# A change to a kernel

A Trainium2 kernel in raw Bass. Each change is traced through the code before it is run; then its result is given, and at the end why.

## The inputs

From the reference program:

~~~python
kernel_name = 'mk_gnn_preln_d2_gnn_r16_6fbc54'
~~~

The reference program's inputs, by name, type and shape:

~~~text
x: float32 [6250, 64]
src: int32 [200000]
dst: int32 [200000]
edge_attr_16: float32 [200000, 16]
L0_gnn_Wl1: float32 [64, 64]
L0_gnn_Wr1: float32 [64, 64]
L0_gnn_a1: float32 [4, 16]
L0_gnn_b1: float32 [64]
L0_gnn_Wl2: float32 [64, 64]
L0_gnn_Wr2: float32 [64, 64]
L0_gnn_a2: float32 [4, 16]
L0_gnn_b2: float32 [64]
L0_gnn_Wl3: float32 [64, 64]
L0_gnn_Wr3: float32 [64, 64]
L0_gnn_a3: float32 [4, 16]
L0_gnn_b3: float32 [64]
L1_gnn_W_edge: float32 [64, 16]
L1_gnn_b_edge: float32 [64]
L1_gnn_W1: float32 [64, 64]
L1_gnn_b1: float32 [64]
L1_gnn_gamma: float32 [64]
L1_gnn_beta: float32 [64]
L1_gnn_W2: float32 [64, 64]
L1_gnn_b2: float32 [64]
~~~

## The kernel

This version passes the check below. Parts that the changes do not touch are left out, as marked.

~~~python
from contextlib import ExitStack
import numpy as np
import concourse.bass as bass
from concourse import mybir
ALU = mybir.AluOpType
ACT = mybir.ActivationFunctionType
AX = mybir.AxisListType
F32 = mybir.dt.float32
BF16 = mybir.dt.bfloat16
F32R = mybir.dt.float32r
I16 = mybir.dt.int16
I32 = mybir.dt.int32
P = 128
N, C, H, O = 6250, 64, 4, 16
E, KE = 200000, 16
LAYERS = 3
G = 16
J = 1568
TURNS = J // G
# ... lines 20 to 29 stand in the diff
GB = 7
GROUPS = B // GB
EC = tuple(n * P for n in FETCHED)
HOT = tuple(GB * n for n in EC)
ECX, HOTX = max(EC), max(HOT)
PARTS = 2
# ... lines 36 to 41 left out
V = H * HO
TW = C + H
# ... lines 44 to 52 left out
def build(nc, t):
    with ExitStack() as ctx:
        def sb(name, shape, dt=F32):
            return ctx.enter_context(nc.sbuf_tensor("sb_" + name, shape, dt))
        def sem(name):
            return ctx.enter_context(nc.semaphore(name))
        def two(name):
            return [sem(f"{name}{k}") for k in range(2)]
        xl_table = nc.dram_tensor("xl_table", (NB, TW), F32, kind="Internal").ap()
        xr_table = nc.dram_tensor("xr_table", (NB, C), F32, kind="Internal").ap()
        marks = nc.dram_tensor("marks", (EP + NB, C), F32, kind="Internal").ap()
# ... lines 64 to 71 stand in the diff
        x = sb("x", [P, B, C])
# ... lines 73 to 90 left out
        XL = hot_f[1][:, 0:B * TW].rearrange("p (b r) -> p b r", b=B)
# ... lines 92 to 96 left out
        at = PARTS * B * TW
        staged, staged_code = [], []
# ... lines 99 to 103 left out
        left = wide[:, at:at + GB * TW]
        at += GB * TW
        attr = wide[:, at:at + 4 * P].rearrange("p (k e) -> p k e", k=2)
        assert at + 4 * P <= 2 * NB + 256
# ... lines 108 to 114 stand in the diff
        wa = sb("wa", [C, LAYERS, C])
# ... lines 116 to 150 left out
        xl = sb("xl", [P, 2, G, TW])
        mark = sb("mark", [P, 2, G, C])
# ... lines 153 to 158 left out
        lr = sb("lr", [P, G, C])
# ... lines 160 to 162 left out
        v_in = sb("v_in", [P, V, G1])
# ... lines 164 to 177 stand in the diff
        v_denom = v_turn[:, C:V, :]
        v_lin = v_in[:, 0:C, :]
# ... lines 180 to 182 left out
        pG = ctx.enter_context(nc.psum_tensor("pG", [P, MOST, 512], F32))
        pT, pP = pG[:, 0:2, :], pG[:, 2:4, :]
        pB = ctx.enter_context(nc.psum_tensor("pB", [P, 1536], F32))
        xr = pB[:, 0:C * G].rearrange("p (c g) -> p c g", g=G)
        at = C * G
# ... lines 188 to 197 left out
        at = V
# ... lines 199 to 228 left out
        s_code, s_hot, s_wide = two("code_in"), two("one_hot_built"), two("one_hot_widened")
        s_hot_out, s_hot_in = two("one_hot_stored"), two("one_hot_in")
        s_pg, s_sel, s_rows = two("pe_gathered"), two("rows_selected"), two("rows_copied")
        s_parts = sem("xl_parts_ready")
        s_part_steps, s_pick, s_mask = sem("dve_part_steps"), sem("dve_pick_steps"), sem("pick_masks_ready")
        s_idx, s_mark, s_xl = two("idx_in"), two("mark_in"), two("xl_gathered")
        s_passed = sem("waits_passed")
        s_xr_carried, s_xr_begun = sem("xr_carried"), sem("xr_begun")
        s_same, s_xrin, s_xr, s_added = sem("same_spread"), sem("xr_row_turned"), sem("xr_scanned"), sem("s_added")
# ... lines 238 to 260 left out
        def chain(eng, signal, base=0):
# ... lines 262 to 265 left out
            def last():
# ... lines 267 to 272 stand in the diff
            sp.dma_start(dst_i, t["dst_edges"]).then_inc(s_dst, 16)
# ... lines 274 to 280 left out
            sp.dma_start(lane_no[:, :], t["lane_no"].partition_broadcast(P)).then_inc(s_const, 16)
            sp.dma_start(w_gat[:, :, 0:C], t["w_left"]).then_inc(s_weights, 16)
            sp.dma_start(w_gat[:, :, TW:WW], t["w_right"]).then_inc(s_weights, 16)
            sp.dma_start(a_all[:, :], t["a_rows"].partition_broadcast(P)).then_inc(s_weights, 16)
            sp.dma_start(pe_src, t["src_pe_places"]).then_inc(s_src, 16)
            sp.dma_start(pe_src_r, t["src_pe_edges"]).then_inc(s_src, 16)
            sp.wait_ge(s_zero, 1)
            zeros = node_rows.rearrange("p b c -> p (b c)")
            with sp.Fori(0, J * C // (B * C)) as i:
                sp.dma_start(marks_runs[:, bass.ds(i * (B * C), B * C)], zeros[:, 0:B * C]).then_inc(s_filled, 16)
            sp.dma_start(b_all[:, :], t["b_rows"].partition_broadcast(P)).then_inc(s_late, 16)
# ... lines 292 to 294 left out
            sp.dma_start(be_all[:, :], t["b_edge"].partition_broadcast(P)).then_inc(s_late, 16)
            sp.dma_start(b2_all[:, :], t["b2"].partition_broadcast(P)).then_inc(s_late, 16)
# ... lines 297 to 300 left out
            for part in range(3):
# ... lines 302 to 310 stand in the diff
                sp.dma_start(idx[:, k, :], t["src_edges"][:, k * G:(k + 1) * G]).then_inc(s_idx[k], 16)
            def load_mark(turn, k):
                sp.dma_start(mark[:, k].rearrange("p g c -> p (g c)"),
# ... lines 314 to 328 stand in the diff
                sp.dma_start(state_runs[:, bass.ds(turn * (G * ROW), G * ROW)],
                             turn_out[:, k].rearrange("p g r -> p (g r)")).then_inc(s_stored[k], 16)
# ... lines 331 to 358 stand in the diff
                    sp.dma_start(mark[:, k].rearrange("p g c -> p (g c)"),
                                 marks_runs[:, k * (G * C):(k + 1) * (G * C)]).then_inc(s_mark[k], 16)
            tables_out(0)
            for k in range(2):
                sp.wait_ge(s_hot[k], 1)
# ... lines 364 to 412 stand in the diff
                sp.dma_start(xl_table.rearrange("(p b) c -> p b c", p=P)[:, sl, :], XL[:, sl, :]).then_inc(s_tab_l, 16)
            for k in range(2):
# ... lines 415 to 424 stand in the diff
            for g in range(GROUPS):
# ... lines 426 to 430 left out
        def _(pool):
# ... lines 432 to 443 left out
            def turn_gathers(use, k, blocks):
                pool.wait_ge(s_used[k], use)
                pool.wait_ge(s_idx[k], (use + 1) * 16)
                pool.sem_inc(s_passed, 1)
                for j in blocks:
                    gather(xl[:, k, j, :], xl_table, idx[:, k, j:j + 1]).then_inc(s_xl[k], 16)
            with pool.Fori(0, LAYERS) as l:
# ... lines 451 to 455 left out
                pool.wait_ge(s_tab_r, (l + 1) * (16 * GROUPS))
# ... lines 457 to 463 stand in the diff
                pool.wait_ge(s_stored[1], (l + 1) * (16 * PAIRS))
# ... lines 465 to 479 left out
        def share(k, q):
            lo, hi = SHARES[k][q]
# ... lines 482 to 487 left out
        def _(pe):
# ... lines 489 to 494 left out
            def pe_gather(copied, q, k, n=TW):
                pe.wait_ge(s_rows[q], copied)
                pe.sem_inc(s_passed, 1)
                if q and n == TW:
                    pe.wait_ge(s_pg[0], copied + 1)
                    pe.sem_inc(s_passed, 1)
                lo, hi, bank = share(k, q)
                for a in range(lo, hi):
                    for m in range(GB):
                        for part in range(PARTS):
                            rows = xl_part[part][:, m * GB * TW:(m + 1) * GB * TW].rearrange("p (b c) -> p b c", b=GB)
                            product = pe.matmul(pG[:, bank + a - lo, 0:GB * n], hot[k][:, m, a * P:(a + 1) * P], rows[:, :, 0:n],
                                                start=(m == 0 and part == 0), stop=(m == GB - 1 and part == PARTS - 1))
                product.then_inc(s_pg[q], 1)
# ... lines 509 to 516 left out
            def attention_layer(l, first):
# ... lines 518 to 533 left out
                if first:
                    pe.wait_ge(s_rank, 1)
                    pe.matmul(pB[:, 512:513], next_lane[:, :], ranks_f[:, 0, B - 1:B], start=True, stop=True).then_inc(s_rank, 1)
                    pe.wait_ge(s_fix_map, 1)
# ... lines 538 to 549 stand in the diff
                pe.transpose(pT[0:V, 0, P:2 * P], fin_m[:].rearrange("p o h -> p (o h)"), ident[:, :]).then_inc(s_finT, 1)
# ... lines 551 to 561 left out
            pe.wait_ge(s_parts, (LAYERS + 1) * GROUPS)
# ... lines 563 to 571 stand in the diff
                    for q in range(2):
                        for half in range(2):
                            rows = slice(half * 64, half * 64 + 64)
# ... lines 575 to 583 stand in the diff
# ... lines 584 to 612 left out
        def _(act):
            def copy(out, in_):
                return act.activation(out, in_, ACT.Copy)
# ... lines 616 to 622 left out
# ... lines 623 to 633 stand in the diff
                act.wait_ge(s_xr, scanned)
                copy(same_c[:, :, 1:G], same[:, bass.ds(turn, 1), 2:G1].to_broadcast([P, C, G - 1])).then_inc(s_same, 1)
            def spread_neg(turn):
# ... lines 637 to 643 stand in the diff
                act.wait_ge(s_pg[q], used)
                act.sem_inc(s_passed, 1)
                lo, hi, bank = share(k, q)
                copy(hot[k][:, :, lo * P:hi * P], staged[k][:, :, lo * P:hi * P]).then_inc(s_wide[q], 1)
            def widen_both(ready, filled, used, k, n=TW):
# ... lines 649 to 665 stand in the diff
            def hand_out_first(first_done, k):
                act.wait_ge(s_first_sums, first_done)
                copy(turn_out[:, k, :, 0:SUMS[2]], s_run[:, 0:SUMS[2], 1:G1].rearrange("p v g -> p g v"))
            def hand_out(all_done, k, lo=0):
                act.wait_ge(s_sums, all_done)
                copy(turn_out[:, k, :, lo:V], s_run[:, lo:V, 1:G1].rearrange("p v g -> p g v")).then_inc(s_out, 1)
            def hand_out_linear(all_done, stored, turn, k):
                act.wait_ge(s_sums, all_done)
                act.wait_ge(s_stored[k], stored)
                rows = turn_out[:, k].rearrange("p g r -> p (g r)")[:, 0:G * C]
                copy(rows.rearrange("p (g c) -> p g c", g=G), lin_run[:, :, 1:G1].rearrange("p c g -> p g c")).then_inc(s_out, 1)
                act.wait_ge(s_out, all_done)
                act.dma_start(agg_runs[:, bass.ds(turn * (G * C), G * C)], rows).then_inc(s_stored[k], 16)
# ... lines 679 to 682 left out
            def sums_carry():
                copy(v_in[:, :, 0:1], s_run[:, :, G:G1])
            def attention_turn(l, i, k, fresh=False, ahead=3):
# ... lines 686 to 691 stand in the diff
                    copy(xr_carry[:, :].unsqueeze(2), xr[:, :, G - 1:G]).then_inc(s_xr_carried, 1)
# ... lines 693 to 700 left out
                else:
                    act.wait_ge(s_xr_carried, l * (TURNS - 1) + turn + 1)
                    act.sem_inc(s_passed, 1)
# ... lines 704 to 718 stand in the diff
                else:
                    sums_carry()
                    hand_out_max(use * 16, k)
# ... lines 722 to 724 left out
            def attention_layer(l, fresh):
                for g in range(GROUPS):
                    act.wait_ge(s_hT, l * GROUPS + (g + 1))
                    copy(hT[:, 0:4, :], pT[0:C, 0, :].rearrange("p (i q) -> p i q", i=4))
                    copy(hT[:, 4:GB, :], pT[0:C, 1, 0:3 * P].rearrange("p (i q) -> p i q", i=3)).then_inc(s_hTc, 1)
                    act.wait_ge(s_pp, l * GROUPS + (g + 1))
                    for lo, both in ((0, pG[:, 2, 0:3 * WW]), (3, pG[:, 3, 0:3 * WW]), (6, pB[:, 0:WW])):
                        both = both.rearrange("p (i q) -> p i q", q=WW)
                        n = both.shape[1]
                        copy(XL[:, g * GB + lo:g * GB + lo + n, :], both[:, :, 0:TW])
                        ins = copy(XR[:, g * GB + lo:g * GB + lo + n, :], both[:, :, TW:WW])
                    ins.then_inc(s_xlxr, 1)
# ... lines 737 to 767 stand in the diff
                    for k in range(2):
                        attention_turn(l, i, k, fresh=fresh)
                for ahead in (3, 2, 1, 0):
# ... lines 771 to 779 left out
            def low_part(g):
                act.wait_ge(s_left, g + 1)
                copy(xl_part[1][:, g * GB * TW:(g + 1) * GB * TW], left).then_inc(s_parts, 1)
            for g in range(GROUPS):
# ... lines 784 to 791 left out
                copy(xl_part[0][:, g * GB * TW:(g + 1) * GB * TW], XL[:, sl, :].rearrange("p b c -> p (b c)")).then_inc(s_high, 1)
            low_part(GROUPS - 1)
            def relu_rows(turn, turn_all):
                act.wait_ge(s_sums, turn_all)
                copy(same_part.rearrange("p (c g) -> p c g", g=G1), same[:, bass.ds(turn, 1), :].to_broadcast([P, LIN_SUMS[1], G1]))
                copy(v_lin[:, :, 0:1], lin_run[:, :, G:G1]).then_inc(s_same, 1)
                act.wait_ge(s_lin, turn + 1)
                act.activation(v_lin[:, :, 1:G1], s[:].rearrange("p g c -> p c g"), ACT.Relu).then_inc(s_lin_relu, 1)
            def linear_turn(i, k, first=False, last=False):
# ... lines 801 to 821 stand in the diff
# ... lines 822 to 833 left out
            for g in range(GROUPS):
                act.wait_ge(s_zT, g + 1)
                copy(zT[:, g * GB * P:(g * GB + 4) * P], pT[0:C, 0, :])
                copy(zT[:, (g * GB + 4) * P:(g + 1) * GB * P], pT[0:C, 1, 0:3 * P]).then_inc(s_zTc, 1)
# ... lines 838 to 852 left out
        def _(dve):
# ... lines 854 to 979 left out
            def build_one_hot(built, k):
                dve.wait_ge(s_code[k], (built + 1) * 16)
                dve.sem_inc(s_passed, 1)
                ts(staged[k].rearrange("p m e -> p (m e)"), staged_code[k], code_no[:, 0:1], None, ALU.is_equal).then_inc(s_hot[k], 1)
            def select_stage(k, q, stage, width=TW):
                lo, hi, bank = share(k, q)
                n = (3, 2, 1)[stage] * width
                at = (4, 2, 1)[stage] * width
                rows = pG[:, bank:bank + hi - lo, :]
                return dve.copy_predicated(rows[:, :, 0:n], over(pick_turn[:, k, stage, lo:hi], n), rows[:, :, at:at + n])
            def select_rows(gathered, masked, selects, k, q, width=TW):
                dve.wait_ge(s_mask, masked)
                dve.sem_inc(s_passed, 1)
                dve.wait_ge(s_pg[q], gathered)
                dve.sem_inc(s_passed, 1)
                select_stage(k, q, 0, width).then_inc(s_pick, 1)
                dve.wait_ge(s_pick, selects * 2 + 1)
                dve.sem_inc(s_passed, 1)
                select_stage(k, q, 1, width).then_inc(s_pick, 1)
                dve.wait_ge(s_pick, selects * 2 + 2)
                dve.sem_inc(s_passed, 1)
                select_stage(k, q, 2, width).then_inc(s_sel[q], 1)
            def cut_parts(g, base):
                done, last, steps = chain(dve, s_part_steps, base + g * 2)
                src = XL[:, g * GB:(g + 1) * GB, :].rearrange("p b c -> p (b c)")
# ... lines 1005 to 1008 left out
            def begin_xr(turn_all, turn, k, carried):
                dve.wait_ge(s_xrin, turn_all + 1)
# ... lines 1011 to 1022 left out
            def linear_sums(turn_all):
                dve.wait_ge(s_out, turn_all)
                for lo, hi in zip(LIN_SUMS[:-2], LIN_SUMS[1:-1]):
                    scan_sums(same_part, lo, hi)
                scan_sums(same_part, LIN_SUMS[-2], LIN_SUMS[-1]).then_inc(s_sums, 1)
            def attention_turn(l, i, k, last=False, build=False):
# ... lines 1029 to 1039 stand in the diff
                e_turn = e_in[:, 0, :, 1:G1]
                done(red(e_turn.rearrange("p h g -> p g h"), lr[:].rearrange("p g (h o) -> p g h o", h=H), AX.X, ALU.add)); steps_done()
                done(tt(e_turn, e_turn, xl[:, k, :, C:TW].rearrange("p g h -> p h g"), ALU.add)); steps_done()
# ... lines 1043 to 1049 left out
                if last:
# ... lines 1051 to 1053 left out
                    dve.wait_ge(s_used[k], use + 1)
# ... lines 1055 to 1058 left out
                    scan_sums(f_flat, SUMS[1], SUMS[2]).then_inc(s_first_sums, 1)
# ... lines 1060 to 1069 stand in the diff
                    dve.wait_ge(s_v, turn_all)
                    tt(v_g[:].rearrange("p g (h o) -> p g h o", h=H), xl_heads, weights, ALU.mult).then_inc(s_used[k], 1)
                    dve.wait_ge(s_pick, picks + 1)
                    dve.sem_inc(s_passed, 1)
                    select_stage(1 - k, 0, 1).then_inc(s_pick, 1)
                    begin_xr(turn_all + 1, bass.ds(turn + 1, 1), 1 - k, l * (TURNS - 1) + turn + 1)
                    dve.wait_ge(s_pick, picks + 2)
# ... lines 1077 to 1085 stand in the diff
                    dve.wait_ge(s_v, turn_all + 1)
                    dve.wait_ge(s_out, turn_all)
                    scan_sums(f_flat, SUMS[0], SUMS[1])
                    dve.wait_ge(s_pick, picks + 3)
# ... lines 1090 to 1092 left out
                    dve.wait_ge(s_pick, picks + 4)
# ... lines 1094 to 1098 left out
            def attention_layer(l, build, nodes=True):
                for g in range(GROUPS):
                    dve.wait_ge(s_xlxr, l * GROUPS + (g + 1))
                    cut_parts(g, l * (2 * GROUPS))
# ... lines 1103 to 1110 stand in the diff
                dve.sem_inc(s_passed, 1)
# ... lines 1112 to 1118 stand in the diff
                attention_turn(l, PAIRS - 2, 0, build=build)
# ... lines 1120 to 1131 left out
            def fix_group(l, g, n=V):
# ... lines 1133 to 1137 left out
                dve.copy_predicated(node_rows[:, sl, 0:n], over(fix_mask[:, sl].bitcast(I32), n), pF[:, :, 0:n]).then_inc(s_fixed, 1)
# ... lines 1139 to 1168 left out
            def node_groups(l):
                cp(row_p, b_all[:, bass.ds(l * C, C)])
                done, last, steps = chain(dve, s_node, l * K_NODE)
                for g in range(GROUPS):
# ... lines 1173 to 1180 left out
                    ts(h[:, sl, :], h[:, sl, :], floor_all[:, bass.ds(l, 1)], None, ALU.max).then_inc(s_h, 1)
# ... lines 1182 to 1193 left out
            def left_part(g):
                dve.wait_ge(s_high, g + 1)
                dve.wait_ge(s_parts, LAYERS * GROUPS + g)
                src = XL[:, g * GB:(g + 1) * GB, :].rearrange("p b c -> p (b c)")
                tt(left, src, xl_part[0][:, g * GB * TW:(g + 1) * GB * TW].bitcast(F32), ALU.subtract).then_inc(s_left, 1)
# ... lines 1199 to 1226 left out
            left_part(GROUPS - 1)
# ... lines 1228 to 1243 stand in the diff
                dve.sem_inc(s_used[k], 1)
# ... lines 1245 to 1306 left out
def kernel(**inputs):
# ... lines 1308 to 1313 left out
    src = np.zeros(EP, np.int32)
# ... lines 1315 to 1318 left out
    dst[-1] = N + 1
# ... lines 1320 to 1325 stand in the diff
        "dst_edges": dst[1:1 + EP].reshape(P, J),
        "dst_before": dst[0:EP].reshape(P, J),
        "dst_next_run": dst[1 + J::J].reshape(P, 1),
# ... lines 1329 to 1337 left out
# ... lines 1338 to 1345 stand in the diff
        "run_no": (np.arange(P, dtype=np.float32) * J).reshape(P, 1),
        "lane_no": np.arange(P, dtype=np.float32),
# ... lines 1348 to 1354 left out
~~~

## The check

Each version is built for the chip and then run in the instruction-level simulator with its race detector on. The run must end, and the outputs must be finite and agree with the reference within bounds. A version can fail by a data race, a semaphore race, a deadlock, NaN or inf, wrong values, a read of memory that it has not written, or a refusal by the build. The simulator fills memory that was never written with NaN and refuses most reads of bytes that still belong to an earlier tile.

## Change 1, to the kernel above

~~~diff
--- before.py
+++ after.py
@@ -20,10 +20,13 @@
 PAIRS = TURNS // 2
 FETCHED = (4, 5)
 PAIR = sum(FETCHED)
+STEPS = TURNS + 2
+STEP_PAIRS = PAIRS + 1
 MOST = max(FETCHED)
 SHARES = tuple(((0, n - 2), (n - 2, n)) for n in FETCHED)
 SHARE_BANK = (0, MOST - 2)
 GD = tuple(G - n for n in FETCHED)
+AHEAD_AT = tuple(GD[0] - PAIR + k * FETCHED[0] for k in range(2))
 EP = P * J
 B = 49
 NB = P * B
@@ -64,8 +67,8 @@
         state_rows = nc.dram_tensor("state_rows", (EP + 1, ROW), F32, kind="Internal").ap()
         agg_rows = nc.dram_tensor("agg_rows", (EP + 1, C), F32, kind="Internal").ap()
         splitters = nc.dram_tensor("splitters", (SROWS,), I32, kind="Internal").ap()
-        codes = nc.dram_tensor("codes", (TURNS, HOTX), I16, kind="Internal").ap()
-        hots = nc.dram_tensor("hots", (TURNS, P, HOTX), BF16, kind="Internal").ap()
+        codes = nc.dram_tensor("codes", (STEPS, HOTX), I16, kind="Internal").ap()
+        hots = nc.dram_tensor("hots", (STEPS, P, HOTX), BF16, kind="Internal").ap()
         marks_runs = marks[0:EP, :].rearrange("(p j) c -> p (j c)", p=P)
         state_runs = state_rows[0:EP, :].rearrange("(p j) c -> p (j c)", p=P)
         agg_runs = agg_rows[0:EP, :].rearrange("(p j) c -> p (j c)", p=P)
@@ -108,7 +111,7 @@
         ident = sb("ident", [P, P])
         node_no = sb("node_no", [P, B])
         code_no = sb("code_no", [P, 1])
-        pick = sb("pick", [P, 3, PAIRS * PAIR])
+        pick = sb("pick", [P, 3, STEP_PAIRS * PAIR])
         pick_turn = sb("pick_turn", [P, 2, 3, MOST], I32)
         run_no = sb("run_no", [P, 1])
         w_gat = sb("w_gat", [C, LAYERS, WW])
@@ -164,14 +167,14 @@
         v_g = sb("v_g", [P, G, C])
         s_run = sb("s_run", [P, V, G1])
         turn_out = sb("turn_out", [P, 2, G, ROW])
-        pe_src = s[0:TURNS].rearrange("p g c -> p (g c)")[:, 0:ECX].bitcast(I32)
-        pe_tmp = lr[0:TURNS].rearrange("p g c -> p (g c)")[:, 0:ECX]
+        pe_src = s[0:STEPS].rearrange("p g c -> p (g c)")[:, 0:ECX].bitcast(I32)
+        pe_tmp = lr[0:STEPS].rearrange("p g c -> p (g c)")[:, 0:ECX]
         out_flat = turn_out[:].rearrange("p k g r -> p (k g r)")
-        src_r = out_flat[:, 0:3 * PAIRS * PAIR].rearrange("p (a n) -> p a n", a=3)
-        pe_codes = [xl[0:TURNS, 1].rearrange("p g c -> p (g c)")[:, 0:3 * ECX // 2].bitcast(I16),
-                    v_g[0:TURNS].rearrange("p g c -> p (g c)")[:, 0:3 * ECX // 2].bitcast(I16),
-                    out_flat[0:TURNS, 3 * PAIRS * PAIR + 1:3 * PAIRS * PAIR + 1 + ECX // 2].bitcast(I16)]
-        pe_src_r = v_in[:].rearrange("p v g -> p (v g)")[:, 0:PAIRS * PAIR].bitcast(I32)
+        src_r = out_flat[:, 0:3 * STEP_PAIRS * PAIR].rearrange("p (a n) -> p a n", a=3)
+        pe_codes = [xl[0:STEPS, 1].rearrange("p g c -> p (g c)")[:, 0:3 * ECX // 2].bitcast(I16),
+                    v_g[0:STEPS].rearrange("p g c -> p (g c)")[:, 0:3 * ECX // 2].bitcast(I16),
+                    out_flat[0:STEPS, 3 * STEP_PAIRS * PAIR:3 * STEP_PAIRS * PAIR + ECX // 2].bitcast(I16)]
+        pe_src_r = v_in[:].rearrange("p v g -> p (v g)")[:, 0:STEP_PAIRS * PAIR].bitcast(I32)
         src_r_flat = src_r[:, 0, :]
         v_turn = v_in[:, :, 1:G1]
         v_heads = v_turn[:, 0:C, :].rearrange("p (o h) g -> p g h o", h=H)
@@ -267,6 +270,8 @@
                 eng.wait_ge(signal, base + count[0])
             return done, last, count
         K_TURN, K_ENDS, K_NODE = 5, 10, 4 * GROUPS
+        def rows_of(l, uses, k):
+            return uses * (16 * GD[k]) - (l + 1) * (16 * PAIR) if k == 0 else uses * (16 * GD[k])
         block = ctx.enter_context(nc.Block())
         @block.sync
         def _(sp):
@@ -302,9 +307,9 @@
                 sp.dma_start(codes[:, 3 * part * ECX:min(3 * part + 3, GB) * ECX], pe_codes[part]).then_inc(s_code_out, 16)
             sp.wait_ge(s_code_out, 48)
             sp.wait_ge(s_index, 1)
-            def code_row(turn, k):
+            def code_row(step, k):
                 sp.dma_start(staged_code[k].rearrange("p (m e) -> p m e", m=GB),
-                             codes[bass.ds(turn, 1), :].rearrange("a (m e) -> (a m) e", m=GB)[:, ECX - EC[k]:ECX].partition_broadcast(P)
+                             codes[bass.ds(step, 1), :].rearrange("a (m e) -> (a m) e", m=GB)[:, ECX - EC[k]:ECX].partition_broadcast(P)
                              ).then_inc(s_code[k], 16)
             for k in range(2):
                 code_row(k, k)
@@ -314,15 +319,15 @@
                              marks_runs[:, bass.ds(turn * (G * C), G * C)]).then_inc(s_mark[k], 16)
             def load_attr(turn, k):
                 sp.dma_start(attr[:, k, :], t["attr_t"][bass.ds(turn, 1)].rearrange("a p q -> (a p) q")).then_inc(s_attr[k], 16)
-            def next_idx(gathered, turn, k):
-                sp.wait_ge(s_xl[k], gathered * (16 * GD[k]))
+            def next_idx(l, gathered, turn, k):
+                sp.wait_ge(s_xl[k], rows_of(l, gathered, k))
                 sp.sem_inc(s_passed, 1)
                 load_idx(turn, k)
             def load_idx(turn, k):
                 sp.dma_start(idx[:, k, :], t["src_edges"][:, bass.ds(turn * G, G)]).then_inc(s_idx[k], 16)
-            def load_hot(turn, k):
+            def load_hot(step, k):
                 sp.dma_start(staged[k].rearrange("p m e -> p (m e)"),
-                             hots[bass.ds(turn, 1)].rearrange("a p e -> (a p) e")[:, 0:HOT[k]]).then_inc(s_hot_in[k], 16)
+                             hots[bass.ds(step, 1)].rearrange("a p e -> (a p) e")[:, 0:HOT[k]]).then_inc(s_hot_in[k], 16)
             def store_turn(turn_all, turn, k):
                 sp.wait_ge(s_out, turn_all + 1)
                 sp.sem_inc(s_passed, 1)
@@ -331,28 +336,29 @@
             def next_mark(turn_all, ahead, k):
                 sp.wait_ge(s_xr, turn_all + 1)
                 load_mark(ahead, k)
-            def next_hot(turn_all, ahead, k):
-                sp.wait_ge(s_wide[1], turn_all + 2)
+            def next_hot(widened, ahead, k):
+                sp.wait_ge(s_wide[1], widened)
                 sp.sem_inc(s_passed, 1)
                 load_hot(ahead, k)
-            def fresh_hot(built, turn, k):
+            def fresh_hot(built, step, k):
                 sp.wait_ge(s_hot[k], built)
                 sp.sem_inc(s_passed, 1)
-                store_hot(turn, k)
-            def store_hot(turn, k):
-                sp.dma_start(hots[bass.ds(turn, 1)].rearrange("a p e -> (a p) e")[:, 0:HOT[k]], staged[k].rearrange("p m e -> p (m e)")).then_inc(s_hot_out[k], 16)
-            def load_code(stored, widened, turn, k):
+                store_hot(step, k)
+            def store_hot(step, k):
+                sp.dma_start(hots[bass.ds(step, 1)].rearrange("a p e -> (a p) e")[:, 0:HOT[k]], staged[k].rearrange("p m e -> p (m e)")).then_inc(s_hot_out[k], 16)
+            def load_code(stored, widened, step, k):
                 sp.wait_ge(s_hot_out[k], stored * 16)
                 sp.sem_inc(s_passed, 1)
                 sp.wait_ge(s_wide[1], widened)
                 sp.sem_inc(s_passed, 1)
-                code_row(turn, k)
+                code_row(step, k)
             def tables_out(l):
                 for g in range(GROUPS):
                     sl = slice(g * GB, (g + 1) * GB)
                     sp.wait_ge(s_xlxr, l * GROUPS + (g + 1))
                     sp.dma_start(xl_table.rearrange("(p b) c -> p b c", p=P)[:, sl, :], XL[:, sl, :]).then_inc(s_tab_l, 16)
                     sp.dma_start(xr_table.rearrange("(p b) c -> p b c", p=P)[:, sl, :], XR[:, sl, :]).then_inc(s_tab_r, 16)
+            def first_marks(l):
                 sp.wait_ge(s_marked, (l + 1) * (16 * B))
                 sp.sem_inc(s_passed, 1)
                 for k in range(2):
@@ -364,49 +370,56 @@
                 store_hot(k, k)
             for k in range(2):
                 load_code(1, 1 + k, 2 + k, k)
-            fresh_hot(2, 2, 0)
-            next_idx(1, 2, 0)
+            for k in range(2):
+                fresh_hot(2, 2 + k, k)
+                load_code(2, 3 + k, 4 + k, k)
+            fresh_hot(3, 4, 0)
+            first_marks(0)
+            next_idx(0, 1, 2, 0)
             with sp.Fori(0, PAIRS - 3) as i:
                 for k in range(2):
                     next_mark(2 * i + k, 2 * i + (2 + k), k)
-                    fresh_hot(i + (k + 2), 2 * i + (3 + k), 1 - k)
-                    load_code(i + 2, 2 * i + (3 + k), 2 * i + (4 + k), k)
-                    next_idx(i + (1 + k), 2 * i + (3 + k), 1 - k)
+                    fresh_hot(i + (k + 3), 2 * i + (5 + k), 1 - k)
+                    load_code(i + 3, 2 * i + (5 + k), 2 * i + (6 + k), k)
+                    next_idx(0, i + (1 + k), 2 * i + (3 + k), 1 - k)
                     store_turn(2 * i + k, 2 * i + k, k)
             for turn in range(TURNS - 6, TURNS):
                 if turn + 2 < TURNS:
                     next_mark(turn, turn + 2, turn % 2)
                 if turn + 3 < TURNS:
-                    fresh_hot((turn + 3) // 2 + 1, turn + 3, (turn + 3) % 2)
+                    fresh_hot((turn + 5) // 2 + 1, turn + 5, (turn + 5) % 2)
                 if turn + 4 < TURNS:
-                    load_code((turn + 4) // 2, turn + 3, turn + 4, turn % 2)
+                    load_code((turn + 6) // 2, turn + 5, turn + 6, turn % 2)
                 if turn + 1 < TURNS:
-                    next_idx((turn + 1) // 2 + 1, (turn + 3) % TURNS, (turn + 1) % 2)
+                    next_idx(0, (turn + 1) // 2 + 1, (turn + 3) % TURNS, (turn + 1) % 2)
                 store_turn(turn, turn, turn % 2)
             sp.wait_ge(s_local, 16)
             for k in range(2):
-                sp.wait_ge(s_hot_out[k], 16 * PAIRS)
-                sp.wait_ge(s_wide[1], TURNS - 1 + k)
+                sp.wait_ge(s_hot_out[k], 16 * STEP_PAIRS)
+                sp.wait_ge(s_wide[1], STEPS - 1 + k)
                 load_hot(k, k)
             with sp.Fori(1, LAYERS) as l:
                 tables_out(l)
-                sp.wait_ge(s_wide[1], l * TURNS + 1)
-                sp.sem_inc(s_passed, 1)
-                load_hot(2, 0)
-                next_idx(l * PAIRS + 1, 2, 0)
+                for step in range(2, 5):
+                    next_hot(l * STEPS + (step - 1), step, step % 2)
+                first_marks(l)
+                next_idx(l, l * PAIRS + 1, 2, 0)
                 with sp.Fori(0, PAIRS - 2) as i:
                     for k in range(2):
                         next_mark(l * TURNS + 2 * i + k, 2 * i + (2 + k), k)
-                        next_hot(l * TURNS + 2 * i + k, 2 * i + (3 + k), 1 - k)
-                        next_idx(l * PAIRS + i + (1 + k), 2 * i + (3 + k), 1 - k)
+                        next_hot(l * STEPS + 2 * i + (k + 4), 2 * i + (5 + k), 1 - k)
+                        next_idx(l, l * PAIRS + i + (1 + k), 2 * i + (3 + k), 1 - k)
                         store_turn(l * TURNS + 2 * i + k, 2 * i + k, k)
                 for turn in range(TURNS - 4, TURNS):
                     if turn + 2 < TURNS:
                         next_mark(l * TURNS + turn, turn + 2, turn % 2)
                     if turn + 1 < TURNS:
-                        next_hot(l * TURNS + turn, (turn + 3) % TURNS, (turn + 1) % 2)
-                        next_idx(l * PAIRS + ((turn + 1) // 2 + 1), (turn + 3) % TURNS, (turn + 1) % 2)
+                        if turn + 3 < TURNS:
+                            next_hot(l * STEPS + (turn + 4), turn + 5, (turn + 1) % 2)
+                        next_idx(l, l * PAIRS + ((turn + 1) // 2 + 1), (turn + 3) % TURNS, (turn + 1) % 2)
                     store_turn(l * TURNS + turn, turn, turn % 2)
+                for k in range(2):
+                    next_hot(l * STEPS + (STEPS - 1 + k), l * 2 + (k - 2), k)
             for g in range(GROUPS):
                 sl = slice(g * GB, (g + 1) * GB)
                 sp.wait_ge(s_gin, g + 1)
@@ -415,10 +428,10 @@
                 sp.dma_start(attr[:, k, :], t["attr_t"][k]).then_inc(s_attr[k], 16)
             with sp.Fori(0, PAIRS - 1) as i:
                 for k in range(2):
-                    sp.wait_ge(s_xl[k], (i + (LAYERS * PAIRS + 1)) * (16 * GD[k]))
+                    sp.wait_ge(s_xl[k], rows_of(LAYERS - 1, i + (LAYERS * PAIRS + 1), k))
                     load_idx(2 * i + (2 + k), k)
-                    sp.wait_ge(s_wide[1], 2 * i + (LAYERS * TURNS + k + 1))
-                    load_hot(2 * i + (2 + k), k)
+                    sp.wait_ge(s_wide[1], 2 * i + (LAYERS * STEPS + k + 1))
+                    load_hot(2 * i + (4 + k), k)
                     sp.wait_ge(s_ea[k], i + 1)
                     load_attr(2 * i + (2 + k), k)
             result = t["out"].rearrange("(p b) c -> p b c", p=P)
@@ -457,7 +470,9 @@
                 pool.wait_ge(s_tab_l, (l + 1) * (16 * GROUPS))
                 pool.sem_inc(s_passed, 1)
                 gather(xr_first[:, :], xr_table, run_first[:, 0:1]).then_inc(s_xr_first, 16)
-                with pool.Fori(0, PAIRS) as i:
+                turn_gathers(l * PAIRS, 0, range(AHEAD_AT[0]))
+                turn_gathers(l * PAIRS, 1, range(GD[1]))
+                with pool.Fori(1, PAIRS) as i:
                     for k in range(2):
                         turn_gathers(l * PAIRS + i, k, range(GD[k]))
                 pool.wait_ge(s_stored[0], (l + 1) * (16 * PAIRS))
@@ -538,12 +553,12 @@
                     pe.matmul(pB[:, 576:576 + B], fix_part[:, :], fix_block[:, :], start=True, stop=True).then_inc(s_fix_map, 1)
                 pe.wait_ge(s_parts, (l + 1) * GROUPS)
                 pe.sem_inc(s_passed, 1)
-                with pe.Fori(0, PAIRS) as i:
+                with pe.Fori(0, STEP_PAIRS) as i:
                     for k in range(2):
                         for q in range(2):
-                            pe.wait_ge(s_wide[q], l * TURNS + 2 * i + (k + 1))
+                            pe.wait_ge(s_wide[q], l * STEPS + 2 * i + (k + 1))
                             pe.sem_inc(s_passed, 1)
-                            pe_gather(l * TURNS + 2 * i + k, q, k)
+                            pe_gather(l * STEPS + 2 * i + k, q, k)
                 pe.wait_ge(s_fin, l + 1)
                 pe.sem_inc(s_passed, 1)
                 pe.transpose(pT[0:V, 0, 0:P], fin_s[:, :], ident[:, :])
@@ -563,9 +578,9 @@
             pe.sem_inc(s_passed, 1)
             with pe.Fori(0, PAIRS) as i:
                 for k in range(2):
-                    pe.wait_ge(s_wide[0], 2 * i + (LAYERS * TURNS + k + 1))
+                    pe.wait_ge(s_wide[0], 2 * i + (LAYERS * STEPS + k + 1))
                     pe.sem_inc(s_passed, 1)
-                    pe_gather(2 * i + (LAYERS * TURNS + k), 0, k, C)
+                    pe_gather(2 * i + (LAYERS * STEPS + k), 0, k, C)
                     pe.wait_ge(s_attr[k], (i + 1) * 16)
                     pe.wait_ge(s_ea_used, 2 * i + k)
                     pe.sem_inc(s_passed, 1)
@@ -575,9 +590,9 @@
                             product = pe.matmul(pE[:, half * 512 + q * 256:half * 512 + q * 256 + 256], attr[rows, k, q * P:(q + 1) * P],
                                                 w_blk[rows, half * 256:half * 256 + 256], start=True, stop=True)
                     product.then_inc(s_ea[k], 1)
-                    pe.wait_ge(s_wide[1], 2 * i + (LAYERS * TURNS + k + 1))
+                    pe.wait_ge(s_wide[1], 2 * i + (LAYERS * STEPS + k + 1))
                     pe.sem_inc(s_passed, 1)
-                    pe_gather(2 * i + (LAYERS * TURNS + k), 1, k, C)
+                    pe_gather(2 * i + (LAYERS * STEPS + k), 1, k, C)
             pe.wait_ge(s_fin, LAYERS + 1)
             pe.transpose(pT[0:C, 0, 0:P], fin_s[:, 0:C], ident[:, :]).then_inc(s_finT, 1)
             pe.wait_ge(s_rsc, LAYERS + 1)
@@ -623,11 +638,12 @@
             act.dma_start(split_all, splitters.partition_broadcast(P)).then_inc(s_split_in, 16)
             act.wait_ge(s_std, 1)
             act.activation(stat[:, 2, :], stat[:, 1, :], ACT.Sqrt).then_inc(s_std, 1)
-            def rows_copied(selected, used, q, k, n=TW):
+            def rows_copied(selected, used, q, k, n=TW, ahead=False):
                 act.wait_ge(s_sel[q], selected)
                 act.wait_ge(s_used[k], used)
                 lo, hi, bank = share(k, q)
-                copy(xl[:, k, GD[k] + lo:GD[k] + hi, 0:n], pG[:, bank:bank + hi - lo, 0:n]).then_inc(s_rows[q], 1)
+                buf, at = (0, AHEAD_AT[k]) if ahead else (k, GD[k])
+                copy(xl[:, buf, at + lo:at + hi, 0:n], pG[:, bank:bank + hi - lo, 0:n]).then_inc(s_rows[q], 1)
             def turn_masks(i, k):
                 copy(pick_turn[:, k, :, 0:FETCHED[k]], pick[:, :, bass.ds(i * PAIR + k * FETCHED[0], FETCHED[k])]).then_inc(s_mask, 1)
             def spread_same(scanned, turn):
@@ -637,7 +653,7 @@
                 act.activation(neg_h[:, :, :], same[:, bass.ds(turn, 1), :].to_broadcast([P, H, G1]), ACT.Identity, bias=neg_col[:, 0:1], scale=-NEG).then_inc(s_e_carried, 1)
             def turn_marks(marked, k):
                 act.wait_ge(s_mark[k], marked)
-                copy(xr[:, :, 1:G], mark[:, k, 1:G, :].rearrange("p g c -> p c g")).then_inc(s_xrin, 1)
+                copy(xr[:, :, 1:G].rearrange("p c g -> p g c"), mark[:, k, 1:G, :]).then_inc(s_xrin, 1)
             def widen(ready, filled, used, k, q, n=TW):
                 act.wait_ge(ready[k], filled)
                 act.sem_inc(s_passed, 1)
@@ -649,17 +665,17 @@
                 for q in range(2):
                     widen(ready, filled, used, k, q, n)
             def widen_first(l, i, k, fresh):
-                used = l * TURNS + 2 * i + (k + 2)
+                used = l * STEPS + 2 * i + (k + 4)
                 if fresh:
-                    widen(s_hot, i + (k + 2), used, 1 - k, 0)
+                    widen(s_hot, i + (k + 3), used, 1 - k, 0)
                 else:
-                    widen(s_hot_in, (l * PAIRS + i) * 16 - (PAIRS - 2 - k) * 16, used, 1 - k, 0)
+                    widen(s_hot_in, (l * STEP_PAIRS + i) * 16 - (STEP_PAIRS - 3 - k) * 16, used, 1 - k, 0)
             def widen_second(l, i, k, fresh):
-                used = l * TURNS + 2 * i + (k + 1)
+                used = l * STEPS + 2 * i + (k + 3)
                 if fresh:
-                    widen(s_hot, i + 2, used, k, 1)
+                    widen(s_hot, i + 3, used, k, 1)
                 else:
-                    widen(s_hot_in, (l * PAIRS + i) * 16 - (PAIRS - 2) * 16, used, k, 1)
+                    widen(s_hot_in, (l * STEP_PAIRS + i) * 16 - (STEP_PAIRS - 3) * 16, used, k, 1)
             def hand_out_max(stored, k):
                 act.wait_ge(s_stored[k], stored)
                 copy(turn_out[:, k, :, V:ROW], m_run[:, k, :, 1:G1].rearrange("p h g -> p g h"))
@@ -686,6 +702,7 @@
                 use = l * PAIRS + i
                 turn = 2 * i + k
                 turn_all = l * TURNS + 2 * i + k
+                selected = l * STEPS + 2 * i + (k + 4)
                 last = ahead == 0
                 if not last:
                     act.wait_ge(s_added, turn_all + 1)
@@ -704,15 +721,15 @@
                     turn_marks((use + k + 1) * 16, 1 - k)
                     act.wait_ge(s_used[k], use + 1)
                     sums_factors().then_inc(s_f, 1)
-                    rows_copied(turn_all + 2, use + k, 0, 1 - k)
+                    rows_copied(selected, use + k, 0, 1 - k)
                     copy(v_turn[:, 0:C, :].rearrange("p c g -> p g c"), v_g[:].rearrange("p g (h o) -> p g o h", h=H)).then_inc(s_v, 1)
                     copy(e_in[:, 0, :, 0:1], m_run[:, k, :, G:G1])
                     spread_neg(turn + 1)
                     if ahead >= 2:
                         widen_second(l, i, k, fresh)
                         spread_same(turn_all + 2, turn + 2)
-                        turn_masks(i + 1, k)
-                    rows_copied(turn_all + 2, use + k, 1, 1 - k)
+                        turn_masks(i + 2, k)
+                    rows_copied(selected, use + k, 1, 1 - k)
                 act.wait_ge(s_sums, turn_all + 1)
                 if last:
                     hand_out(turn_all + 1, k, SUMS[2])
@@ -737,31 +754,35 @@
                 act.wait_ge(s_masks, 1)
                 spread_same(l * TURNS, 0)
                 spread_neg(0)
-                turn_masks(0, 0)
+                for k in range(2):
+                    turn_masks(0, k)
+                def widen_step(step, q):
+                    if fresh:
+                        widen(s_hot, step // 2 + 1, max(step - 1, 0), step % 2, q)
+                    else:
+                        widen(s_hot_in, (l - 1) * (STEP_PAIRS * 16) + (step // 2 + 1) * 16, l * STEPS + max(step - 1, 0), step % 2, q)
                 if fresh:
                     act.wait_ge(s_filled, 16 * (2 + J // B))
-                    widen_both(s_hot, 1, 0, 0)
-                else:
-                    widen_both(s_hot_in, (l - 1) * (PAIRS * 16) + 16, l * TURNS, 0)
+                for q in range(2):
+                    widen_step(0, q)
                 act.wait_ge(s_parts, (l + 1) * GROUPS)
                 act.sem_inc(s_passed, 1)
                 act.wait_ge(s_tab_l, (l + 1) * (16 * GROUPS))
                 act.sem_inc(s_passed, 1)
-                if fresh:
-                    widen_both(s_hot, 1, 0, 1)
-                else:
-                    widen_both(s_hot_in, (l - 1) * (PAIRS * 16) + 16, l * TURNS, 1)
                 for q in range(2):
-                    rows_copied(l * TURNS + 1, l * PAIRS, q, 0)
+                    widen_step(1, q)
+                for step in range(3):
+                    for q in range(2):
+                        rows_copied(l * STEPS + (step + 1), l * PAIRS, q, step % 2, ahead=step < 2)
+                    if step < 2:
+                        turn_masks(1, step)
+                        for q in range(2):
+                            widen_step(step + 2, q)
                 act.wait_ge(s_start, l + 1)
                 act.sem_inc(s_passed, 1)
                 turn_marks((l * PAIRS + 1) * 16, 0)
                 spread_same(l * TURNS + 1, 1)
-                turn_masks(0, 1)
-                if fresh:
-                    widen(s_hot, 2, 1, 0, 0)
-                else:
-                    widen(s_hot_in, (l - 1) * (PAIRS * 16) + 32, l * TURNS + 1, 0, 0)
+                widen_step(4, 0)
                 if fresh:
                     act.activation(rf[0:1, 0:1], stat[0:1, 0, 0:1], ACT.Exp)
                 with act.Fori(0, PAIRS - 2) as i:
@@ -801,21 +822,22 @@
                 use = i + LAYERS * PAIRS
                 turn = 2 * i + k
                 turn_all = 2 * i + (k + LAYERS * TURNS)
+                step_all = 2 * i + (k + LAYERS * STEPS)
                 if not first:
                     relu_rows(turn - 1, turn_all - 1)
                     if not last:
-                        widen_both(s_hot_in, (i + k) * 16 + ((LAYERS - 1) * PAIRS + 1) * 16, turn_all, 1 - k, C)
-                rows_copied(turn_all + 1, use, 0, k, C)
+                        widen_both(s_hot_in, (i + k) * 16 + ((LAYERS - 1) * STEP_PAIRS + 1) * 16, step_all, 1 - k, C)
+                rows_copied(step_all + 1, use, 0, k, C)
                 if not last:
-                    turn_masks(i + k, 1 - k)
+                    turn_masks(i + (k + 1), 1 - k)
                 if not first:
                     hand_out_linear(turn_all, (use + k - 1) * 16, turn - 1, 1 - k)
-                rows_copied(turn_all + 1, use, 1, k, C)
-            turn_masks(0, 0)
-            widen_both(s_hot_in, (LAYERS - 1) * (PAIRS * 16) + 16, LAYERS * TURNS, 0, C)
+                rows_copied(step_all + 1, use, 1, k, C)
+            turn_masks(1, 0)
+            widen_both(s_hot_in, (LAYERS - 1) * (STEP_PAIRS * 16) + 16, LAYERS * STEPS, 0, C)
             act.wait_ge(s_parts, (LAYERS + 1) * GROUPS)
             act.wait_ge(s_tab_l, 16 * GROUPS * (LAYERS + 1))
-            widen_both(s_hot_in, (LAYERS - 1) * (PAIRS * 16) + 16, LAYERS * TURNS, 1, C)
+            widen_both(s_hot_in, (LAYERS - 1) * (STEP_PAIRS * 16) + 16, LAYERS * STEPS, 1, C)
             linear_turn(0, 0, first=True)
             linear_turn(0, 1)
             with act.Fori(1, PAIRS - 1) as i:
@@ -1029,11 +1051,12 @@
                 use = l * PAIRS + i
                 turn = 2 * i + k
                 turn_all = l * TURNS + 2 * i + k
+                step_all = l * STEPS + 2 * i + (k + 2)
                 done, steps_done, steps = chain(dve, s_turn, turn_all * K_TURN)
                 dve.wait_ge(s_xr, turn_all + 1)
                 for q in range(2):
-                    dve.wait_ge(s_rows[q], turn_all + 1)
-                dve.wait_ge(s_xl[k], (use + 1) * (16 * GD[k]))
+                    dve.wait_ge(s_rows[q], step_all + 1)
+                dve.wait_ge(s_xl[k], rows_of(l, use + 1, k))
                 tt(s[:], xl[:, k, :, 0:C], xr.rearrange("p c g -> p g c"), ALU.add).then_inc(s_added, 1)
                 dve.wait_ge(s_added, turn_all + 1)
                 done(dve.scalar_tensor_tensor(out=lr[:], in0=s[:], scalar=0.0, in1=blocks(a_turn, G), op0=ALU.max, op1=ALU.mult)); steps_done()
@@ -1060,10 +1083,10 @@
                     scan_sums(f_flat, SUMS[2], SUMS[3])
                     scan_sums(f_flat, SUMS[3], SUMS[4]).then_inc(s_sums, 1)
                 else:
-                    picks = (turn_all + 1) * 4
-                    dve.wait_ge(s_mask, turn_all + 2)
+                    picks = (step_all + 1) * 4
+                    dve.wait_ge(s_mask, step_all + 2)
                     dve.sem_inc(s_passed, 1)
-                    dve.wait_ge(s_pg[0], turn_all + 2)
+                    dve.wait_ge(s_pg[0], step_all + 2)
                     dve.sem_inc(s_passed, 1)
                     select_stage(1 - k, 0, 0).then_inc(s_pick, 1)
                     dve.wait_ge(s_w, turn_all + 1)
@@ -1077,9 +1100,9 @@
                     dve.sem_inc(s_passed, 1)
                     select_stage(1 - k, 0, 2).then_inc(s_sel[0], 1)
                     if build:
-                        build_one_hot(i + (1 + k), 1 - k)
+                        build_one_hot(i + (2 + k), 1 - k)
                     scan_xr(turn_all + 1)
-                    dve.wait_ge(s_pg[1], turn_all + 2)
+                    dve.wait_ge(s_pg[1], step_all + 2)
                     dve.sem_inc(s_passed, 1)
                     select_stage(1 - k, 1, 0).then_inc(s_pick, 1)
                     dve.wait_ge(s_f, turn_all + 1)
@@ -1103,8 +1126,11 @@
                 ts(a_turn, a_all[:, bass.ds(l * C, C)], 1.0 - SLOPE, None, ALU.mult)
                 dve.memset(e_in[:, 0, :, 0:1], NEG)
                 dve.memset(v_in[:, :, 0:1], 0.0)
-                for q in range(2):
-                    select_rows(l * TURNS + 1, l * TURNS + 1, l * (2 * TURNS) + q, 0, q)
+                for step in range(3):
+                    for q in range(2):
+                        select_rows(l * STEPS + (step + 1), l * STEPS + (step + 1), l * (2 * STEPS) + (2 * step + q), step % 2, q)
+                    if build and step < 2:
+                        build_one_hot(1, step)
                 dve.wait_ge(s_xr_first, (l + 1) * 16)
                 cp(xr_carry[:, :], xr_first[:, :]).then_inc(s_start, 1)
                 dve.wait_ge(s_start, l + 1)
@@ -1112,7 +1138,7 @@
                 begin_xr(l * TURNS, slice(0, 1), 0, None)
                 scan_xr(l * TURNS)
                 if build:
-                    build_one_hot(1, 0)
+                    build_one_hot(2, 0)
                 with dve.Fori(0, PAIRS - 2) as i:
                     for k in range(2):
                         attention_turn(l, i, k, build=build)
@@ -1228,16 +1254,17 @@
             def linear_turn(i, k, first=False):
                 turn = 2 * i + k
                 turn_all = 2 * i + (k + LAYERS * TURNS)
-                selects = 4 * i + (2 * k + 2 * LAYERS * TURNS)
+                step_all = 2 * i + (k + LAYERS * STEPS)
+                selects = 4 * i + (2 * k + 2 * LAYERS * STEPS)
                 if not first:
                     dve.wait_ge(s_lin_relu, turn)
                     dve.wait_ge(s_same, turn_all)
                     linear_sums(2 * i + (LAYERS * TURNS + k - 1))
-                select_rows(turn_all + 1, turn_all + 1, selects, k, 0, C)
-                select_rows(turn_all + 1, turn_all + 1, selects + 1, k, 1, C)
-                dve.wait_ge(s_rows[0], turn_all + 1)
-                dve.wait_ge(s_rows[1], turn_all + 1)
-                dve.wait_ge(s_xl[k], (i + (LAYERS * PAIRS + 1)) * (16 * GD[k]))
+                select_rows(step_all + 1, step_all + 1, selects, k, 0, C)
+                select_rows(step_all + 1, step_all + 1, selects + 1, k, 1, C)
+                dve.wait_ge(s_rows[0], step_all + 1)
+                dve.wait_ge(s_rows[1], step_all + 1)
+                dve.wait_ge(s_xl[k], rows_of(LAYERS - 1, i + (LAYERS * PAIRS + 1), k))
                 dve.wait_ge(s_ea[k], i + 1)
                 tt(s[:], xl[:, k, :, 0:C], pE.rearrange("p (g c) -> p g c", g=G), ALU.add).then_inc(s_lin, 1)
                 dve.wait_ge(s_lin, turn + 1)
@@ -1320,6 +1347,9 @@
     attr = np.zeros((EP, KE), np.float32)
     attr[:E] = arr["edge_attr_16"]
     attr_t = attr.reshape(P, TURNS, 2, 2, 4, KE).transpose(1, 2, 4, 5, 3, 0).reshape(TURNS, P, 2 * P)
+    by_turn = src.reshape(P, TURNS, G)
+    ahead = [by_turn[:, 0:1, AHEAD_AT[k] + FETCHED[k] - MOST:AHEAD_AT[k] + FETCHED[k]] for k in range(2)]
+    by_step = np.concatenate(ahead + [by_turn[:, :, G - MOST:]], axis=1)
     data = {
         "x_nodes": x_nodes,
         "src_edges": src.reshape(P, J),
@@ -1338,8 +1368,8 @@
         "channel_cols": np.stack([arr["L1_gnn_b1"], arr["L1_gnn_gamma"], arr["L1_gnn_beta"]], axis=1),
         "b_edge": arr["L1_gnn_b_edge"],
         "b2": arr["L1_gnn_b2"],
-        "src_pe_places": src.reshape(P, TURNS, G)[:, :, G - MOST:].transpose(1, 2, 0).reshape(TURNS, ECX),
-        "src_pe_edges": np.concatenate([src.reshape(P, TURNS, G)[:, k::2, GD[k]:] for k in range(2)], axis=2).reshape(P, PAIRS * PAIR),
+        "src_pe_places": by_step.transpose(1, 2, 0).reshape(STEPS, ECX),
+        "src_pe_edges": np.concatenate([by_step[:, k::2, MOST - FETCHED[k]:] for k in range(2)], axis=2).reshape(P, STEP_PAIRS * PAIR),
         "code_no": (np.arange(P, dtype=np.float32) * GB).reshape(P, 1),
         "identity": np.eye(P, dtype=np.float32),
         "node_no": np.arange(NB, dtype=np.float32).reshape(P, B),
~~~

### Trace

1. Hunks in order.
   - Constants: STEPS=100, STEP_PAIRS=50, AHEAD_AT=(3,7).
   - `codes` and `hots` have 100 rows; `pick`, `pe_src`, `pe_tmp`, `src_r`, `pe_codes` and `pe_src_r` are resized.
   - New `rows_of` for the `s_xl` thresholds.
   - SP: `next_hot`, `fresh_hot` and `load_code` are counted in steps. `first_marks` is split out of `tables_out` and called after the new hot and code loads. Loop offsets move by two steps.
   - Pool: turn 0 gathers 3 rows into buffer 0, and the loop starts at 1.
   - PE: 50 pairs of steps; `s_wide` and `s_rows` thresholds in STEPS.
   - ACT: `rows_copied(ahead=...)`, the axis order in `turn_marks`, widen counts, a three-step prologue, linear counts.
   - DVE: three `select_rows` steps in the prologue, `build_one_hot(1, step)` inside it, `build_one_hot(2, 0)` after `scan_xr`, shifted counts.
   - Host: `by_step` with the two ahead steps in front.

2. Sizes. `src_r` takes 3*450=1350 words; `pe_codes[2]` takes words 1350 to 1670 of `out_flat`, disjoint from it. `out_flat` holds 2*16*ROW words. ROW is at least V=H*HO, and `v_in` is [P, V, G1]; with V at least C=64, that is at least 2048 words. 100 partitions are legal. `pe_src_r` needs 450 words of `v_in`. The sizes fit.

3. Do the ahead slots cover buffer 0? Pool writes 0..2, step 0 writes 3..6, step 1 writes 7..11 and step 2 writes 12..15. All sixteen are covered once. On the host, `ahead[0]` is columns 2..6, of which the last four are 3..6; `ahead[1]` is 7..11. The slots agree with the data.

4. `rows_of(0,1,0)` = 192-144 = 48 = 3*16. At l=1 with 50 uses it is 9600-288 = 9312: 48 full uses (9216) plus two of 48 (96) = 9312. The linear pass subtracts 432 for three layers. The counts hold.

5. PE and ACT hot counts. Step s reuses `hot[s%2]` from step s-2, so `used` must be s-1.
   - `widen_step(4,0)` uses 3.
   - `widen_first` at turn 0 treats step 5 with used 4 and `s_hot` 3.
   - At turn 94, i=47 and k=0, it treats step 99 with used 98 and `s_hot` 50.
   - `s_hot_in` at l=1, i=0, k=0 is 800-752 = 48, the third load of buffer 1, which is step 5.

   These close.

6. Masks. The prologue makes four (steps 0 to 3) and turns 0..95 make 96 more, 100 in total. Turn 0 of DVE waits for `step_all + 2` = 4. The overwrite of `pick_turn[:,0]` by `turn_masks(1, 0)` follows `rows_copied` of both q, which waited for `s_sel`. In the linear pass `turn_masks(1,0)` gives 301, the number `select_rows` awaits.

7. PSUM banks. Share q=0 uses banks 0..2 and q=1 banks 3..4. The Trainium skill asks for guarding by bank and quadrant. PE refills a share only after `pe.wait_ge(s_rows[q], copied)`, and the DVE select waits for `s_pg[q]`. Steps 0 to 2 follow the same chain in the prologue, so no collision shows.

8. SP prologue of layer 0, run by hand:
   - `tables_out(0)` passes; it no longer loads marks.
   - `s_hot[k]` >= 1 is met by build 0; rows 0 and 1 are stored.
   - `load_code(1, 1+k, 2+k, k)` waits for `s_wide[1]` 1 and 2, met by `widen_step(0,1)` and `widen_step(1,1)`.
   - `fresh_hot(2,2,0)` waits for `s_hot[0]` >= 2, met by `build_one_hot(1, 0)` after the DVE selects of step 0.
   - `load_code(2,3,4,0)` waits for `s_wide[1]` >= 3, met by `widen_step(2,1)`, which itself waits for that same build. ACT has copied the step 0 rows by then.
   - `fresh_hot(2,3,1)` and `load_code(2,4,5,1)` are met the same way by step 1 and `widen_step(3,1)`.
   - `fresh_hot(3, 4, 0)` does `sp.wait_ge(s_hot[0], 3)`.
   - Only after that wait does `first_marks(0)` run.

9. Who brings `s_hot[0]` to 3? Its increments are in `build_one_hot(built, 0)`. Build 0 gives 1, `build_one_hot(1, 0)` gives 2, and the third is `build_one_hot(2, 0)`. On DVE the third stands after `begin_xr(l * TURNS, slice(0, 1), 0, None)` and `scan_xr`.

10. Can DVE pass `begin_xr` by then? It begins with `dve.wait_ge(s_xrin, turn_all + 1)`, so it needs 1 at l=0. The increment of `s_xrin` is in ACT's `turn_marks`, which first does `act.wait_ge(s_mark[k], marked)` with `(l * PAIRS + 1) * 16` = 16 and k=0. `s_mark[0]` rises through the DMA in `first_marks`, or through `load_mark`, called by `next_mark` in the later loop. Both are on SP behind `fresh_hot(3, 4, 0)`.

11. The cycle is therefore: SP at `s_hot[0]` >= 3, DVE at `s_xrin` >= 1, ACT at `s_mark[0]` >= 16, and the mark DMA on SP behind its wait. Could a left-out line break it? The old code loaded the marks inside `tables_out(0)`, ahead of every `fresh_hot`, and its `fresh_hot(2,2,0)` was met by `build_one_hot(1,0)` after `scan_xr`. The new third build keeps that position after `scan_xr`, while the marks moved behind it. The prologue adds one build per buffer, at `build_one_hot(1, step)` for steps 0 and 1; that is already counted. Were an unseen build extra, the old `s_hot` numbering would also have been off by one, since build index b waits for `(b+1)*16` on `s_code`. A hidden third build before `begin_xr` would need a third code row in `staged_code[0]`, and build 2 is the one that uses it.

12. Layers 1 and 2: `next_hot(l*STEPS+3, 4, 0)` waits only for `widen_step(2,1)`, which stands in the ACT prologue before `turn_marks`. The same order of calls is harmless there; only the fresh layer has the DVE build in the chain.

13. Remaining places. `turn_marks` reorders the axes of both operands alike, so the elements are the same. The final SP loads in layer 1 target rows `l*2-2` = 0 and 1; in layer 2 they target rows 2 and 3, which the linear pass wants. These are sound.

14. Weighing: slots, counts, masks and banks agree. The wait cycle in layer 0 depends on no timing and is met before the first attention turn. The forecast is that SP, ACT and DVE stop for ever, with PE and Pool waiting behind them.

Verdict before the run: it deadlocks (chance of passing: 4 in 100).

### Result

The version deadlocked.

~~~text
DeadlockException: Deadlock detected!
simulate(): machine quiescent with 8 timeline(s) still parked — deadlock:
  Core 0: ACT waits for SP, SP waits for DVE, DVE waits for ACT.
  The program has branches, so an instruction said to be still to come may never run.
  Core 0: ACT is stuck at I-2840 (Activation, kernel.py:630): mark_in0 (Sem161) is 0 and must be >= 16. SP I-160 (DMACopy, kernel.py:365) would add 16, but comes 3 instructions after I-156, where SP is stuck; 6 more instructions would add to it.
  Core 0: SP is stuck at I-156 (EventSemaphore, just before kernel.py:348): one_hot_built0 (Sem141) is 2 and must be >= 3. DVE I-4478 (TensorScalarPtr, kernel.py:1005) would add 1, but comes 4 instructions after I-4472, where DVE is stuck; 1 more instruction would add to it.
  Core 0: DVE is stuck at I-4472 (TensorScalarPtr, kernel.py:1035): xr_row_turned (Sem169) is 0 and must be >= 1. ACT I-2840 (Activation, kernel.py:630) would add 1, but ACT is stuck at it; 11 more instructions would add to it.
  Core 0: PE is stuck at I-1756 (EventSemaphore, just before kernel.py:521): one_hot_widened0 (Sem143) is 4 and must be >= 5. ACT I-2847 (Activation, kernel.py:630) would add 1, but comes 4 instructions after I-2840, where ACT is stuck; 17 more instructions would add to it.
  Core 0: PL is stuck at I-6878 (FusedRegOps, just before kernel.py:446): xl_used0 (Sem172) is 0 and must be >= 1. DVE I-4535 (TensorTensor, kernel.py:1094) would add 1, but comes 2
~~~

## Why change 1 failed

Another version passed the same check. Against the failing version (the hunks that bear on the fault; 9 others are left out):

~~~diff
--- before.py
+++ after.py
@@ -1129,16 +1130,14 @@
                 for step in range(3):
                     for q in range(2):
                         select_rows(l * STEPS + (step + 1), l * STEPS + (step + 1), l * (2 * STEPS) + (2 * step + q), step % 2, q)
-                    if build and step < 2:
-                        build_one_hot(1, step)
+                    if build:
+                        build_one_hot(1 + step // 2, step % 2)
                 dve.wait_ge(s_xr_first, (l + 1) * 16)
                 cp(xr_carry[:, :], xr_first[:, :]).then_inc(s_start, 1)
                 dve.wait_ge(s_start, l + 1)
                 dve.sem_inc(s_passed, 1)
                 begin_xr(l * TURNS, slice(0, 1), 0, None)
                 scan_xr(l * TURNS)
-                if build:
-                    build_one_hot(2, 0)
                 with dve.Fori(0, PAIRS - 2) as i:
                     for k in range(2):
                         attention_turn(l, i, k, build=build)
~~~

The message reports a wait cycle in layer 0. SP stands at `fresh_hot(3, 4, 0)`, which needs `s_hot[0]` >= 3, while the value is 2: build 0 and `build_one_hot(1, 0)` have counted. The third increment is `build_one_hot(2, 0)` on DVE, placed after `begin_xr` and `scan_xr`. DVE stands in `begin_xr` at `dve.wait_ge(s_xrin, turn_all + 1)`, needing 1. That increment is in ACT's `turn_marks`, which waits for `s_mark[0]` >= 16. The mark DMA is in `first_marks(0)`, issued on SP after the blocked `fresh_hot`. Each queue is in order, so none moves.

The rule comes from the code and the message, which names the three waits.

The earlier passing kernel loaded the marks inside `tables_out(0)`, before any `fresh_hot`, and made its third build later, inside the turn loop.

The repair moves the third build into the prologue's step loop as `build_one_hot(1 + step // 2, step % 2)`, ahead of `begin_xr`. Its code row 4 comes from `load_code(2, 3, 4, 0)`, also ahead of the stuck wait, so the cycle is cured. The `rows_of` thresholds (9312 for l=1, first use, k=0, where the old formula gave 9600) match the rows that Pool now gathers and do not bear on it.

A chip would hang too (not run): the Trainium skill's page on debugging hangs lists an unsatisfiable set of semaphore waits as a cause.

The trace in hindsight. The forecast was right. Steps 9 to 11 decided it: the third `s_hot[0]` increment sits behind `s_xrin`, which sits behind the marks, which sit behind `fresh_hot(3, 4, 0)`. The message gives the same values, 2 of 3, 0 of 1 and 0 of 16, and shows PE and Pool parked as step 14 foresaw. Step 4's 48 and 9312 recount correctly, as do step 6's 100 masks and 301. Step 11 leaned partly on reasoning about left-out lines, and the message settles that doubt: no unseen build lifts the count above 2. The passing run supports steps 3 to 7 only for the simulator, and only as far as its 9 unprinted hunks leave that code alone.

To carry over. When a load is moved behind new waits on an in-order queue, follow each new wait to its increment and check that no engine on that path needs the moved load first. Do this separately for the first layer, where a build stands in for a stored copy.
